# A change to a kernel

A Trainium2 kernel in raw Bass for eight cores. Each change is traced through the code before it is run; then its result is given, and at the end why.

## The inputs

From the reference program:

~~~python
kernel_name = 'mk_vit_tower_d1_tok_img768_r4_8f8e4e'
~~~

The reference program's inputs, by name, type and shape, before any split over the cores:

~~~text
x: float32 [64, 3, 224, 224]
L0_tok_W: float32 [192, 768]
L0_tok_b: float32 [192]
L0_attn_qkv_w: float32 [576, 192]
L0_attn_proj_w: float32 [192, 192]
L0_attn_proj_b: float32 [192]
L0_attn_rpe_w: float32 [16, 8]
L0_ffn_w_fc_sh: float32 [192, 192]
L0_ffn_w_proj_sh: float32 [192, 192]
L0_ffn_w1: float32 [8, 192, 192]
L0_ffn_w2: float32 [8, 192, 192]
L0_ffn_router_w: float32 [8, 192]
L0_ffn_balance_bias: float32 [8]
~~~

## The kernel

This version passes the check below. Parts that the changes do not touch are left out, as marked.

~~~python
import numpy as np
import concourse.bass as bass
from concourse import mybir
from concourse.alu_op_type import AluOpType as ALU
from contextlib import ExitStack
CORES = 8
IMAGES, CHANNELS, SIDE = 64, 3, 224
GRID = 14
PATCH = SIDE // GRID
TOKENS = GRID * GRID
C = 192
HEADS = 12
HD = C // HEADS
EXPERTS = 8
EPS = 1e-5
PAIRS = IMAGES // 2 // CORES
HALF = TOKENS // 2
TILES = 4
PT = 2 * TOKENS
# ... lines 20 to 23 left out
SLOT = 32
GROUPS = HEADS // 4
NEAR = 3
VD = C + HEADS * NEAR
HID = (EXPERTS + 1) * C
HT = (HID + 127) // 128
# ... lines 30 to 33 left out
UNITS = 2 * HEADS // 2
OGROUPS = 2 * GROUPS
PROB_BUFS = 2
SPREAD_BUFS = 4
WARMERS = 3
COPIES = 128 // EXPERTS
EARLY_GATES = 2
ALL_UNITS = PAIRS * UNITS
HEADS_IN_ALL = 2 * ALL_UNITS
SCORES, PROBT = 4, 4
# ... lines 44 to 50 stand in the diff
GATED_AT = {9: (0, 1), 10: (2, 3), 11: (4, 5), 12: (6, 7), 13: (8,), 14: (9, 10), 15: (11,)}
VECTOR_TILES = ((), (), (), (3, 5, 7, 9, 10, 11))
PASS_TILES = ((0, 1, 2, 3, 4), (5, 6, 7, 8), (9, 10, 11, 12, 13))
CHUNKS_AT = {(11, 0): ((0, 0, 0),), (12, 0): ((0, 0, 1),), (13, 0): ((0, 1, 0),), (13, 1): ((0, 1, 1),),
             (14, 0): ((1, 0, 0), (1, 0, 1)), (14, 1): ((1, 1, 0),), (15, 0): ((1, 1, 1),),
# ... lines 56 to 60 left out
SLOTS = PAIRS * UNITS + 18
# ... lines 62 to 67 left out
def buckets():
    alpha, beta, gamma = 1.9, 3.8, 15.2
    at = np.stack(np.meshgrid(np.arange(GRID), np.arange(GRID), indexing="ij"), -1).reshape(-1, 2).astype(np.float64)
    far = np.round(np.sqrt(((at[:, None] - at[None]) ** 2).sum(-1)))
    log = np.minimum(np.round(alpha + np.log(np.maximum(far, 1e-09) / alpha) / np.log(gamma / alpha) * (beta - alpha)), beta)
    b = np.where(far <= alpha, np.round(far).astype(np.int64), log.astype(np.int64))
    return b - b.min()
def window(half, bucket):
    b = buckets()[half * HALF:(half + 1) * HALF]
    cols = np.nonzero((b == bucket).any(0))[0]
    return int(cols.min()), int(cols.max()) + 1
def unit(U):
    return U // UNITS, U % UNITS // (HEADS // 2), U % (HEADS // 2)
def planned(table, S):
    return [(f, n) for f in reversed(range(PAIRS)) for n in table.get(S - UNITS * (f + 1), ())]
def qk_due(S):
    if S == 0:
        return [(0, GROUPS - 1)]
    return [((S - at) // UNITS + 1, g) for g, at in enumerate(QK_AT)
            if (S - at) % UNITS == 0 and 1 <= (S - at) // UNITS + 1 < PAIRS]
def tiles_due(S, part):
    return [(f, i) for f in reversed(range(PAIRS)) for i in TILES_AT.get((S - UNITS * (f + 1), part), ())]
# ... lines 90 to 95 left out
def chunks_due(S, part):
    return [(f, *chunk) for f in range(PAIRS - 1) for chunk in CHUNKS_AT.get((S - UNITS * (f + 1), part), ())]
def added_due(table, S):
    due = [(f, *table[S - UNITS * (f + 1)]) for f in range(PAIRS - 1) if S - UNITS * (f + 1) in table]
# ... lines 100 to 102 left out
def shared_by_parts(S, part):
    uses = [(("fc", f, i), True, True) for f, i in tiles_due(S, part)]
    uses += [(("y", f, group, b), not second, second) for f, group, b, second in chunks_due(S, part)]
    if (S, part) in PATCHES_AT:
        q, t = PATCHES_AT[S, part]
        uses.append((("tok", q, t // 2), t % 2 == 0, t % 2 == 1))
    return uses
def ring_uses(S, part):
    p, s = divmod(S, UNITS)
    f, q = p - 1, p + 1
    keys, last = [], []
    U = S - VALUE_LAG
# ... lines 115 to 127 stand in the diff
        if q < PAIRS and s == XT_AT:
            keys += [("xt", q, 0), ("xt", q, 1)]
        keys += [("qk", pair, g, i) for pair, g in qk_due(S) for i in range(2)]
        if q < PAIRS and s == V_AT[0]:
            keys.append(("v", q, 0))
    return [(key, True, True) for key in keys] + shared_by_parts(S, part) + [(key, True, True) for key in last]
def bank_plan():
    bank_of, before, last = {}, {}, {}
# ... lines 136 to 149 left out
    for S in range(SLOTS):
        for part in range(2):
            for key, opens, closes in ring_uses(S, part):
# ... lines 153 to 167 left out
def vit_kernel(nc, a, out):
# ... lines 169 to 174 left out
    with ctx:
        def sb(name, shape, dt=f32):
            return ctx.enter_context(nc.sbuf_tensor(name, shape, dt))
        def sem(name):
            return ctx.enter_context(nc.semaphore(name))
        w_tok = sb("w_tok", [128, KX, C])
        b_tok = sb("b_tok", [HALF, 1, C])
        w_qk = sb("w_qk", [128, 2, 2, 2 * GROUPS * 128], f32r)
        k_far = sb("k_far", [128, 1])
        w_vd = sb("w_vd", [128, 2, 2, VD], f32r)
        w_proj = sb("w_proj", [128, GROUPS, C])
        w_fc = sb("w_fc", [128, 2, 2, HT * 128], f32r)
        w_out = sb("w_out", [128, HT, C])
        b_rt = sb("b_rt", [HALF, TILES, EXPERTS])
# ... lines 189 to 195 stand in the diff
        h = sb("h", [HALF, PAIRS, TILES, C])
        stats = sb("stats", [HALF, 2, TILES, 6])
        moments = sb("moments", [HALF, 2, TILES, 2])
        var_eps = sb("var_eps", [HALF, 2, TILES])
        minus_mean = sb("minus_mean", [HALF, 2, TILES])
# ... lines 201 to 205 left out
        xt = sb("xt", [128, 3, PT], f32r)
        x2t = sb("x2t", [128, 3, PT], f32r)
        queries = sb("queries", [128, GROUPS, PT], f32r)
        k = sb("k", [128, 2, GROUPS, PT], f32r)
        diff = sb("diff", [HALF, TILES, HEADS * NEAR])
        v = sb("v", [HALF, TILES, HEADS, SLOT])
# ... lines 212 to 217 stand in the diff
        picked = sb("picked", [HALF, TILES, EXPERTS])
        top = sb("top", [HALF, TILES, 8])
        top_at = sb("top_at", [HALF, TILES, 8], u32)
        top_no = sb("top_no", [HALF, TILES, 8])
        kept = sb("kept", [HALF, 2, TILES, EXPERTS])
        weight_sum = sb("weight_sum", [HALF, 3, TILES])
        comb_t = sb("comb_t", [128, PT])
        late_gates = sb("late_gates", [128, RT - EARLY_GATES, PT])
        hid = sb("hid", [128, RT + SHARED, PT])
        high = sb("high", [128, PT], f32r)
# ... lines 228 to 230 left out
        early_gates = w_tok[:].rearrange("q k c -> q (k c)")[:, 0:EARLY_GATES * PT].rearrange("q (j t) -> q j t", j=EARLY_GATES)
# ... lines 232 to 238 left out
        def at(*use):
            return bank[BANK_OF[use]]
        w_tok_in, norm_w_in, qk_w_in, attn_w_in, masks_raw_in, fc_w_in, late_w_in = (
            sem("w_tok_in"), sem("norm_w_in"), sem("qk_w_in"), sem("attn_w_in"), sem("masks_raw_in"), sem("fc_w_in"), sem("late_w_in"))
        x_in = [sem(f"x_in_{t}") for t in range(TILES)]
        masks_ready, fc_high_ready, fc_low_ready = sem("masks_ready"), sem("fc_high_ready"), sem("fc_low_ready")
        warm_in, constants_set = sem("warm_in"), sem("constants_set")
        weights_split, qk_w_split, qk_w_ready, bias_w_ready, bias_w_in = (
            sem("weights_split"), sem("qk_w_split"), sem("qk_w_ready"), sem("bias_w_ready"), sem("bias_w_in"))
        tok_ready, first_h_ready, h_raw_in, h_ready = (
            sem("tok_ready"), sem("first_h_ready"), sem("h_raw_in"), sem("h_ready"))
        stats_ready, moments_ready, factors_in, rstd_ready, norm_ready, xn_written, xn_ready = (
            [sem(name + which) for which in ("_1", "_2")]
            for name in ("stats_ready", "moments_ready", "factors_in", "rstd_ready", "norm_ready", "xn_written", "xn_ready"))
        xt_ready, xt_high_in, xt_in = sem("xt_ready"), sem("xt_high_in"), sem("xt_in")
        qk_ready, qk_high_in, qk_in = sem("qk_ready"), sem("qk_high_in"), sem("qk_in")
        v_ready, diff_in, v_in = sem("v_ready"), sem("diff_in"), sem("v_in")
        scores_ready, biased, max_ready, probs_ready = (
# ... lines 257 to 263 stand in the diff
        routing = sem("routing")
        comb_ready, combt_ready, combt_in = sem("comb_ready"), sem("combt_ready"), sem("combt_in")
        gates_in = [sem(f"gates_in_{n}") for n in range(EXPERTS // 2)]
        gated_ready = sem("gated_ready")
        shared_ready, shared_relu, shared_hid = sem("shared_ready"), sem("shared_relu"), sem("shared_hid")
        fc_ready, r_ready, squared, hid_by_pool, hid_by_vector = (
            sem("fc_ready"), sem("r_ready"), sem("squared"), sem("hid_by_pool"), sem("hid_by_vector"))
        y_ready, y_in, y_stored = sem("y_ready"), sem("y_in"), sem("y_stored")
        fc_raw = hid[:].rearrange("q j t -> q (j t)")[:, 0:2 * HT * 128].rearrange("q (c n) -> q c n", c=2)
        qk_raw = probs_rows[:].rearrange("q a b c t -> q (a b c t)")[:, 0:4 * GROUPS * 128].rearrange("q (c n) -> q c n", c=2)
        masks_raw = [o[0:HALF].rearrange("q a g t -> q (a g t)")[:, 2 * VD:2 * VD + NEAR * TOKENS],
                     probs_t[:].rearrange("q u j t -> q (u j t)")[:, 0:NEAR * TOKENS]]
        w_qo = w_proj[:].rearrange("q g c -> q (g c)")[:, 0:2 * CD].rearrange("q (c n) -> q c n", c=2)
        rpe = hid[:].rearrange("q j t -> q (j t)")[:, 2 * HT * 128:2 * HT * 128 + 6 * HEADS * NEAR].rearrange("q (a c n) -> q a c n", a=3, c=2)
        rpe_m, rpe_f, rpe_d = rpe[:, 0], rpe[:, 1], rpe[:, 2]
        w_vd_in = o[:].rearrange("q a g t -> q (a g t)")[:, 0:2 * VD].rearrange("q (c n) -> q c n", c=2)
        def flat(ap):
            return ap.rearrange("q c n -> q (c n)")
        norm_loads = [(b_tok[:], a["b_tok"]), (ident[:], a["ident"]), (low_rows[:], a["low_rows"])]
# ... lines 283 to 289 stand in the diff
            kind, n = use[0], use[1:]
            if kind == "tok":
                engine.wait_ge(*((first_h_ready, n[1] + 1) if n[0] == 0 else (h_raw_in, 2 * (n[0] - 1) + n[1] + 1)))
            elif kind == "bw":
                engine.wait_ge(bias_w_in, n[0] + 1)
            elif kind == "xt":
                engine.wait_ge(xt_in, 2 * n[0] + n[1] + 1)
            elif kind == "qk":
                engine.wait_ge(qk_in, 2 * GROUPS * n[0] + 2 * n[1] + n[2] + 1)
            elif kind == "v":
                engine.wait_ge(v_in, 2 * n[0] + n[1] + 1)
            elif kind == "scores":
                engine.wait_ge(probs_ready, n[0] + 1)
            elif kind == "probst":
# ... lines 304 to 310 stand in the diff
            elif kind == "x2t":
                engine.wait_ge(x2t_in, 2 * n[0] + n[1] + 1)
            elif kind == "shared":
                engine.wait_ge(shared_relu, SHARED * n[0] + n[1] + 1)
            elif kind == "logits":
                engine.wait_ge(exp_ready, n[0] + 1)
            elif kind == "combt":
                engine.wait_ge(combt_in, n[0] + 1)
            elif kind == "y":
                engine.wait_ge(y_in, PASSES * n[0] + 2 * n[1] + n[2] + 1)
            elif by_vector(*n):
# ... lines 322 to 339 left out
        def _(sp):
# ... lines 341 to 357 left out
            load(late_loads, late_w_in)
            for q in range(2, PAIRS):
                load_x(q)
            def load_gates(f):
# ... lines 362 to 364 left out
                def rows_from(e, rows):
                    return comb_t[e:128:EXPERTS, :].unsqueeze(1).to_broadcast([COPIES, rows // COPIES, PT])
# ... lines 367 to 383 left out
        def _(pool):
            pool.memset(minus_half[:], -0.5).then_inc(constants_set, 1)
            pool.memset(one[:], 1.0).then_inc(constants_set, 1)
            pool.memset(zeros[:], 0.0).then_inc(constants_set, 1)
            pool.memset(v[:], 1.0).then_inc(constants_set, 1)
            pool.wait_ge(constants_set, 4)
            def norm_factors(which, n):
# ... lines 391 to 393 left out
                pool.tensor_tensor(neg_mean[:, which], minus_mean[:, which], rstd[:, which], ALU.mult).then_inc(norm_ready[which], 1)
            def token_bias(q, b):
# ... lines 396 to 398 left out
                pool.tensor_tensor(tiles, tiles, b_tok[:].to_broadcast([HALF, 2, C]), ALU.add).then_inc(h_ready, 1)
# ... lines 400 to 404 left out
            def shared_square(f, n):
                tile = hid[:, RT + n, :]
                pool.wait_ge(shared_relu, SHARED * f + n + 1)
                pool.tensor_tensor(tile, tile, tile, ALU.mult).then_inc(shared_hid, 1)
            def tile_squared(f, i):
# ... lines 410 to 413 left out
                pool.tensor_tensor(tile, tile, tile, ALU.mult).then_inc(squared, 1)
            def tile_gated(f, i):
# ... lines 416 to 420 left out
                pool.tensor_tensor(tile, tile, gates(i), ALU.mult).then_inc(hid_by_pool, 1)
            norm_factors(0, 0)
            pool.wait_ge(masks_raw_in, 16 * len(mask_loads))
            for half in range(2):
                pool.tensor_copy(masks[:, half].rearrange("q m t -> q (m t)"), masks_raw[half]).then_inc(masks_ready, 1)
            for S in range(SLOTS):
                p, s = divmod(S, UNITS)
                f, q = p - 1, p + 1
                if 0 <= f < PAIRS and s == X2T_AT:
# ... lines 430 to 440 left out
                if 0 <= f < PAIRS and s == HIDDEN_AT:
# ... lines 442 to 444 left out
        def _(act):
            def fc_high(j):
                cols = slice(j * 128, (j + 1) * 128)
                act.wait_ge(fc_w_in, 16)
                nc.scalar.copy(w_fc[:, 0, :, cols], fc_raw[:, :, cols]).then_inc(fc_high_ready, 1)
            def h_raw(q, b):
                act.wait_ge(tok_ready, TILES * q + 2 * b + 2)
                nc.scalar.copy(h[:, q, 2 * b:2 * b + 2, :],
                               at("tok", q, b)[0:HALF, 0:2 * C].rearrange("q (t c) -> q t c", t=2)).then_inc(h_raw_in, 1)
            def normalised(which, n, src):
# ... lines 455 to 459 left out
                elif n:
# ... lines 461 to 463 left out
                for t in range(TILES):
                    last = nc.scalar.activation(xn[:, t, 0:C], src[:, t, :], ACT.Identity, bias=neg_mean[:, which, t:t + 1],
# ... lines 466 to 468 left out
                nc.scalar.copy(xn[:, :, C:CD], xn[:, :, CLO:C]).then_inc(xn_ready[which], 1)
            def xt_out(q):
                if q > 1:
                    act.wait_ge(x2t_in, 2 * (q - 1))
                for c in range(2):
                    act.wait_ge(xt_ready, 2 * q + c + 1)
                    nc.scalar.copy(xt[:, 0, :] if c == 0 else high[:], at("xt", q, c)[:, 0:PT]).then_inc(xt_high_in, 1)
            def x2t_out(f):
                act.wait_ge(xt_in, 2 * min(f + 2, PAIRS))
                for c in range(2):
                    act.wait_ge(x2t_ready, 2 * f + c + 1)
                    nc.scalar.copy(x2t[:, 0, :] if c == 0 else high[:], at("x2t", f, c)[:, 0:PT]).then_inc(x2t_high_in, 1)
            def qk_high(q, g):
                act.wait_ge(qk_ready, 2 * GROUPS * q + 2 * g + 1)
                nc.scalar.copy(q_high[:, g, :], at("qk", q, g, 0)[:, 0:PT]).then_inc(qk_high_in, 1)
                act.wait_ge(qk_ready, 2 * GROUPS * q + 2 * g + 2)
                nc.scalar.activation(k[:, 0, g, :], at("qk", q, g, 1)[:, 0:PT], ACT.Identity,
                                     bias=k_far[:, 0:1]).then_inc(qk_high_in, 1)
            def v_out(q, b):
                act.wait_ge(v_ready, 2 * q + b + 1)
                before = UNITS * (q - 1) + UNITS // 2 * (b + 1)
                if q:
                    act.wait_ge(max_ready, 2 * before)
                    act.wait_ge(pv_done, before // 2)
                source = at("v", q, b)[0:HALF, 0:2 * VD].rearrange("q (t c) -> q t c", t=2)
                nc.scalar.copy(diff[:, 2 * b:2 * b + 2, :], source[:, :, C:VD]).then_inc(diff_in, 1)
# ... lines 495 to 500 stand in the diff
                    act.wait_ge(probst_ready, 2 * (U - PROB_BUFS + 1))
# ... lines 502 to 508 stand in the diff
                if jt == 0 and U >= SPREAD_BUFS:
                    act.wait_ge(pv_done, (U - SPREAD_BUFS) // 2 + 1)
                nc.scalar.copy(probs_t[:, U % SPREAD_BUFS, jt, :], bank[PROBT][0:HALF, 0:PT]).then_inc(probst_in, 1)
            def o_out(U):
                pair, img, hp = unit(U)
                act.wait_ge(pv_done, U // 2 + 1)
                if pair > 1:
                    act.wait_ge(proj_ready, 2 * (pair - 1))
                nc.scalar.copy(o[:, pair % 2, hp // 2, img * TOKENS:(img + 1) * TOKENS], at("out", U // 2)[:, 0:TOKENS]).then_inc(o_in, 1)
            def shared_out(f):
                hid_free(act, f, 0)
                for n in range(SHARED):
                    act.wait_ge(shared_ready, SHARED * f + n + 1)
                    if n == 0:
                        if f:
                            gates_used(act, f - 1)
                        nc.scalar.copy(logits_t, at("shared", f, n)[LAST_ROWS:LAST_ROWS + EXPERTS, 0:PT]).then_inc(logits_in, 1)
                    nc.scalar.activation(hid[:, RT + n, :], at("shared", f, n)[:, 0:PT],
                                         ACT.Relu).then_inc(shared_relu, 1)
            def tile_out(f, i):
# ... lines 529 to 532 left out
                nc.scalar.activation(hid[:, i, :], at("fc", f, i)[:, 0:PT], ACT.Relu).then_inc(r_ready, 1)
# ... lines 534 to 540 left out
            for S in range(SLOTS):
                p, s = divmod(S, UNITS)
                f, q = p - 1, p + 1
                chain = 0 <= f < PAIRS
                if S < ALL_UNITS:
                    exponentials(S, 0)
                if 0 <= S - 1 < ALL_UNITS:
                    probst_out(S - 1, 0)
                if S == 0:
                    qk_high(0, 1)
                if chain and s == LOGITS_AT:
                    act.wait_ge(logits_ready, f + 1)
                    nc.scalar.activation(sig[:, 0].rearrange("q t e -> q (t e)"),
                                         at("logits", f)[0:HALF, 0:TILES * EXPERTS], ACT.Exp, scale=-1.0).then_inc(exp_ready, 1)
                for tile in tiles_due(S, 0):
                    tile_out(*tile)
                if chain and s == X2T_AT:
# ... lines 558 to 568 left out
                if chain and s == X2T_AT:
                    x2t_out(f)
                if chain and s == HIDDEN_AT:
                    shared_out(f)
                if chain and s == COMB_AT:
# ... lines 574 to 577 left out
                    nc.scalar.copy(comb_t[:], at("combt", f)[:, 0:PT]).then_inc(combt_in, 1)
# ... lines 579 to 582 left out
                for pair, g in qk_due(S):
                    qk_high(pair, g)
# ... lines 585 to 591 left out
        def _(dve):
            def qk_weights(g):
                def of_group(ap):
                    return ap.rearrange("q c (i g n) -> q c i g n", i=2, g=GROUPS)[:, :, :, g, :]
                raw, high_part, low = of_group(qk_raw), of_group(w_qk[:, 0]), of_group(w_qk[:, 1])
                dve.wait_ge(qk_w_in, 16)
                nc.vector.tensor_scalar(raw[:, :, 0, :], raw[:, :, 0, :], HD ** -0.5, None, ALU.mult).then_inc(qk_w_split, 1)
# ... lines 599 to 602 left out
            def bias_weights():
# ... lines 604 to 606 left out
                nc.vector.tensor_scalar(rpe_d, rpe_d, HD ** -0.5, None, ALU.mult).then_inc(weights_split, 1)
            def value_weights():
                for c in range(2):
                    dve.wait_ge(bias_w_ready, c + 1)
                    nc.vector.tensor_copy(w_vd_in[:, c, C:VD], at("bw", c)[:, 0:HEADS * NEAR]).then_inc(bias_w_in, 1)
# ... lines 612 to 619 left out
            def moments_of(which, n):
# ... lines 621 to 627 left out
                nc.vector.tensor_scalar(minus_mean[:, which], moments[:, which, :, 0], -1.0, None,
                                        ALU.mult).then_inc(factors_in[which], 1)
            def low_part(out_ap, value, high):
                return nc.vector.tensor_tensor(out_ap, value, plain(high), ALU.subtract)
            def stack(out_ap, high, value, which, rows=128):
                return nc.vector.scalar_tensor_tensor(out=out_ap, in0=plain(high), scalar=low_rows[0:rows, which:which + 1],
                                                      in1=value, op0=ALU.mult, op1=ALU.add)
            def h_from(b):
                dve.wait_ge(tok_ready, 2 * b + 2)
                nc.vector.tensor_tensor(
                    h[:, 0, 2 * b:2 * b + 2, :], at("tok", 0, b)[0:HALF, 0:2 * C].rearrange("q (t c) -> q t c", t=2),
                    b_tok[:].to_broadcast([HALF, 2, C]), ALU.add).then_inc(first_h_ready, 1)
            def xt_stacks(q):
                dve.wait_ge(xt_high_in, 2 * q + 1)
                low_part(xt[:, 1, :], at("xt", q, 0)[:, 0:PT], xt[:, 0, :]).then_inc(xt_in, 1)
                dve.wait_ge(xt_high_in, 2 * q + 2)
                stack(xt[:, 2, :], high[:], at("xt", q, 1)[:, 0:PT], LOW_CHI).then_inc(xt_in, 1)
            def qk_low(q, g):
                n = 2 * GROUPS * q + 2 * g
                dve.wait_ge(qk_high_in, n + 1)
                stack(queries[:, g, :], q_high[:, g, :], at("qk", q, g, 0)[:, 0:PT], LOW_HD).then_inc(qk_in, 1)
                dve.wait_ge(qk_high_in, n + 2)
                dve.wait_ge(qk_in, n + 1)
                nc.vector.scalar_tensor_tensor(out=k[:, 1, g, :], in0=at("qk", q, g, 1)[:, 0:PT], scalar=k_far[:, 0:1],
                                               in1=plain(k[:, 0, g, :]), op0=ALU.add, op1=ALU.subtract).then_inc(qk_in, 1)
            def bias(U, e):
                pair, img, hp = unit(U)
                done = 2 * U + e
                scores = at("scores", done)
                dve.wait_ge(scores_ready, U + 1)
                if hp == 0 and e == 0:
                    dve.wait_ge(diff_in, 2 * pair + img + 1)
                for i, m in enumerate((2, 1, 0)):
                    for half in range(2):
                        lo, hi = window(half, m)
                        if i:
                            dve.wait_ge(biased, 6 * done + 2 * i + half - 1)
                        of = (2 * hp + e) * NEAR + m
                        sc = scores[0:HALF, half * TOKENS + lo:half * TOKENS + hi]
                        nc.vector.scalar_tensor_tensor(
                            out=sc, in0=masks[:, half, m, lo:hi],
                            scalar=diff[:, 2 * img + half, of:of + 1], in1=sc,
                            op0=ALU.mult, op1=ALU.add).then_inc(biased, 1)
            def row_max(U, e):
                dve.wait_ge(biased, 12 * U + 6 * e + 6)
                if U >= PROB_BUFS:
                    dve.wait_ge(probs_ready, 2 * (U - PROB_BUFS) + e + 1)
                nc.vector.tensor_reduce(neg_max[:, U % PROB_BUFS, e, :],
# ... lines 676 to 686 stand in the diff
                nc.vector.tensor_tensor(rows, at("proj", f, b)[0:HALF, 0:2 * C].rearrange("q (t c) -> q t c", t=2),
                                        rows, ALU.add).then_inc(h2_ready, 1)
                dve.wait_ge(h2_ready, 2 * f + b + 1)
                statistics(1, h[:, f], b)
            def x2t_stacks(f):
                dve.wait_ge(x2t_high_in, 2 * f + 1)
                low_part(x2t[:, 1, :], at("x2t", f, 0)[:, 0:PT], x2t[:, 0, :]).then_inc(x2t_in, 1)
                dve.wait_ge(x2t_high_in, 2 * f + 2)
                stack(x2t[:, 2, :], high[:], at("x2t", f, 1)[:, 0:PT], LOW_CHI).then_inc(x2t_in, 1)
            def route(f):
# ... lines 697 to 705 left out
                then(nc.vector.reciprocal(sig[:, 2], sig[:, 1]))
                then(nc.vector.tensor_tensor(picked[:], sig[:, 2], b_rt[:], ALU.add), ahead_of_max=True)
# ... lines 708 to 714 left out
                for best in range(2):
                    last = nc.vector.tensor_tensor(hot[:, best], expert_no[:],
                                                   top_no[:, :, best:best + 1].to_broadcast([HALF, TILES, EXPERTS]),
# ... lines 718 to 720 left out
                then(nc.vector.tensor_tensor(kept[:, 1], kept[:, 0], sig[:, 2], ALU.mult))
                then(nc.vector.tensor_reduce(weight_sum[:, 0], kept[:, 1], AX.X, ALU.add))
                then(nc.vector.tensor_scalar(weight_sum[:, 1], weight_sum[:, 0], 1e-20, None, ALU.add))
                nc.vector.reciprocal(weight_sum[:, 2], weight_sum[:, 1]).then_inc(comb_ready, 1)
                dve.wait_ge(comb_ready, 2 * f + 1)
                dve.wait_ge(xt_ready, 2 * min(f + 3, PAIRS))
                nc.vector.tensor_tensor(comb[:], kept[:, 1].unsqueeze(2).to_broadcast([HALF, TILES, COPIES, EXPERTS]),
                                        weight_sum[:, 2].unsqueeze(2).unsqueeze(3).to_broadcast([HALF, TILES, COPIES, EXPERTS]),
                                        ALU.mult).then_inc(comb_ready, 1)
            def gated_square(f, i):
                value, tile = at("fc", f, i)[:, 0:PT], hid[:, i, :]
# ... lines 732 to 734 left out
                nc.vector.scalar_tensor_tensor(out=tile, in0=value, scalar=0.0, in1=gates(i),
                                               op0=ALU.max, op1=ALU.mult).then_inc(gated_ready, 1)
                dve.wait_ge(gated_ready, RT * f + i + 1 - relus(f, i + 1))
                nc.vector.tensor_tensor(tile, value, tile, ALU.mult).then_inc(hid_by_vector, 1)
            def pass_added(f, group, b):
                rows = h[:, f, 2 * b:2 * b + 2, :]
# ... lines 741 to 746 left out
                nc.vector.tensor_tensor(y[:, 2 * b:2 * b + 2, :] if last else rows,
                                        at("y", f, group, b)[0:HALF, 0:2 * C].rearrange("q (t c) -> q t c", t=2),
                                        rows, ALU.add).then_inc(y_in, 1)
            def last_y_out():
                f = PAIRS - 1
                dve.wait_ge(y_stored, 2 * 16 * f)
                for b in range(2):
                    dve.wait_ge(y_ready, PASSES * f + b + 1)
                    nc.vector.tensor_tensor(y[:, 2 * b:2 * b + 2, :],
                                            at("last y", b)[0:HALF, 0:2 * C].rearrange("q (t c) -> q t c", t=2),
# ... lines 757 to 773 left out
            dve.wait_ge(masks_ready, 2)
            for S in range(SLOTS):
                p, s = divmod(S, UNITS)
                f, q = p - 1, p + 1
                chain = 0 <= f < PAIRS
# ... lines 779 to 789 stand in the diff
                    h2_from(f, 1)
                    moments_of(1, f)
                if chain and s == X2T_AT + 1:
                    x2t_stacks(f)
                if q < PAIRS and s == XT_AT + 2:
                    xt_stacks(q)
                if chain and s == LOGITS_AT + 1:
                    route(f)
                if added_due(ADDED_FIRST_AT, S):
                    pass_added(*added_due(ADDED_FIRST_AT, S))
# ... lines 800 to 806 stand in the diff
                    statistics(0, h[:, q], 0)
                    statistics(0, h[:, q], 1)
                    moments_of(0, q)
                if chain and s == PROJ_AT:
                    h2_from(f, 0)
# ... lines 812 to 818 left out
        def _(pe):
            def taken(*use):
                if BEFORE[use]:
                    emptied(pe, BEFORE[use])
                return at(*use)
            def bias_weights():
                pe.wait_ge(weights_split, 2)
                for c in range(2):
                    to = taken("bw", c)
                    for kt, kn in ((0, CLO), (1, CHI)):
                        last = nc.tensor.matmul(to[:, 0:HEADS * NEAR], w_qo[0:kn, kt, c * 128:(c + 1) * 128],
                                                rpe_d[0:kn, kt, :], start=kt == 0, stop=kt == 1)
                    last.then_inc(bias_w_ready, 1)
            def transposes(name, n, ready):
                for c in range(2):
                    to = taken(name, n, c)
                    for t in range(TILES):
                        last = nc.tensor.transpose(to[:, t * HALF:(t + 1) * HALF],
                                                   xn[:, t, c * 128:(c + 1) * 128], ident[0:HALF, 0:HALF])
                    last.then_inc(ready, 1)
            def channels(out_ap, w, xs, stationary_x):
                terms = ((w(0, 0), xs(0), 128), (w(0, 0), xs(1), 128), (w(1, 0), xs(0), 128),
                         (w(0, 1), xs(2), 128), (w(1, 1), xs(2), 128))
                for i, (wa, xa, rows) in enumerate(terms):
                    left, right = (xa, wa) if stationary_x else (wa, xa)
                    last = nc.tensor.matmul(out_ap, left[0:rows], right[0:rows], start=i == 0, stop=i == len(terms) - 1)
                return last
            def patch_products(q, t):
                pe.wait_ge(x_in[t], 16 * q + 16)
                to = taken("tok", q, t // 2) if t % 2 == 0 else at("tok", q, t // 2)
                for kt in range(KX):
                    last = nc.tensor.matmul(to[0:HALF, (t % 2) * C:(t % 2 + 1) * C],
# ... lines 851 to 855 left out
            def qk_products(q, g):
# ... lines 857 to 860 left out
                for i in range(2):
                    cols = slice((i * GROUPS + g) * 128, (i * GROUPS + g + 1) * 128)
                    channels(taken("qk", q, g, i)[:, 0:PT], lambda part, c: w_qk[:, part, c, cols],
                             lambda n: xt[:, n, :], False).then_inc(qk_ready, 1)
            def v_products(q, b):
                pe.wait_ge(xt_in, 2 * q + 2)
                to = taken("v", q, b)
                for t in (2 * b, 2 * b + 1):
                    last = channels(to[0:HALF, (t % 2) * VD:(t % 2 + 1) * VD], lambda part, c: w_vd[:, part, c],
                                    lambda n: xt[:, n, t * HALF:(t + 1) * HALF], True)
                last.then_inc(v_ready, 1)
            def scores(U):
                pair, img, hp = unit(U)
                to = [taken("scores", 2 * U + e) for e in range(2)]
                g, slot = divmod(2 * hp, 4)
                if img == 0:
                    pe.wait_ge(qk_in, 2 * GROUPS * pair + 2 * g + 2)
                both = [slice((slot + e) * SLOT, (slot + e + 1) * SLOT) for e in range(2)]
                keys = slice(img * TOKENS, (img + 1) * TOKENS)
                for half in range(2):
                    rows = slice(img * TOKENS + half * HALF, img * TOKENS + (half + 1) * HALF)
                    for part in range(2):
                        for e in range(2):
                            last = nc.tensor.matmul(to[e][0:HALF, half * TOKENS:(half + 1) * TOKENS], queries[both[e], g, rows],
                                                    k[both[e], part, g, keys], start=part == 0, stop=part == 1)
                last.then_inc(scores_ready, 1)
            def probs_transposed(U, jt):
                if jt == 0:
                    pe.wait_ge(probs_ready, 2 * U + 2)
                to = taken("probst", U, jt)
                for e in range(2):
                    for half in range(2):
                        first = e * TOKENS + half * HALF
                        last = nc.tensor.transpose(to[0:HALF, first:first + HALF],
                                                   probs[:, U % PROB_BUFS, e, half, jt * HALF:(jt + 1) * HALF],
                                                   ident[0:HALF, 0:HALF])
                last.then_inc(probst_ready, 1)
            def values(U):
                pair, img, hp = unit(U)
                pe.wait_ge(probst_in, 2 * U + 2)
                if hp == 1:
                    pe.wait_ge(v_in, 2 * pair + img + 1)
                to = taken("out", U // 2)
                for jt in range(2):
                    for n in range(4):
                        last = nc.tensor.matmul(
                            to[n * SLOT:(n + 1) * SLOT, 0:TOKENS], v[:, 2 * img + jt, 2 * hp - 2 + n, :],
# ... lines 908 to 918 stand in the diff
                for t in (2 * b, 2 * b + 1):
                    for g in range(GROUPS):
                        last = nc.tensor.matmul(to[0:HALF, (t % 2) * C:(t % 2 + 1) * C],
                                                o[:, f % 2, g, t * HALF:(t + 1) * HALF], w_proj[:, g, :],
                                                start=g == 0, stop=g == GROUPS - 1)
                last.then_inc(proj_ready, 1)
            def first_product(to, j):
                return channels(to[:, 0:PT], lambda part, c: w_fc[:, part, c, j * 128:(j + 1) * 128], lambda n: x2t[:, n, :], False)
            def shared_products(f):
# ... lines 928 to 930 left out
                for n, j in enumerate(SHARED_ORDER):
                    first_product(taken("shared", f, n), j).then_inc(shared_ready, 1)
            def logits_transposed(f):
                pe.wait_ge(logits_in, f + 1)
                to = taken("logits", f)
                for t in range(TILES):
                    last = nc.tensor.matmul(to[0:HALF, t * EXPERTS:(t + 1) * EXPERTS],
                                            logits_t[:, t * HALF:(t + 1) * HALF],
                                            ident[LAST_ROWS:LAST_ROWS + EXPERTS, LAST_ROWS:LAST_ROWS + EXPERTS],
                                            start=True, stop=True)
                last.then_inc(logits_ready, 1)
            def gates_transposed(f):
                pe.wait_ge(comb_ready, 2 * f + 2)
                to = taken("combt", f)
                for t in range(TILES):
                    last = nc.tensor.transpose(to[:, t * HALF:(t + 1) * HALF],
                                               comb[:, t].rearrange("q a e -> q (a e)"), ident[0:HALF, 0:HALF])
                last.then_inc(combt_ready, 1)
            def tile_products(f, i):
                first_product(taken("fc", f, i), i).then_inc(fc_ready, 1)
            def second_operands(f, n):
# ... lines 952 to 957 left out
                return hid[:, RT + n if shared else j, :], w_out[:, j, :]
            def second_chunk(f, group, b, second):
                to = at("y", f, group, b) if second else taken("y", f, group, b)
                t = 2 * b + second
                for i, n in enumerate(PASS_TILES[group]):
                    tile, weights = second_operands(f, n)
                    last = nc.tensor.matmul(to[0:HALF, second * C:(second + 1) * C], tile[:, t * HALF:(t + 1) * HALF], weights,
# ... lines 965 to 967 left out
            def last_second_products(tiles):
                operands = [(n, *second_operands(PAIRS - 1, n)) for n in tiles]
                for b in range(2):
                    to = taken("last y", b) if 0 in tiles else at("last y", b)
                    if 0 in tiles:
                        for part in range(4):
                            nc.tensor.matmul(to[0:HALF, part * C // 2:(part + 1) * C // 2], zeros[:, 0:HALF], zeros[:, 0:C // 2],
                                             start=part == 0, stop=False)
                    for n, tile, weights in operands:
                        for t in (2 * b, 2 * b + 1):
                            last = nc.tensor.matmul(to[0:HALF, (t % 2) * C:(t % 2 + 1) * C], tile[:, t * HALF:(t + 1) * HALF],
                                                    weights, start=False, stop=n == HT - 1 and t % 2 == 1)
                    if HT - 1 in tiles:
                        last.then_inc(y_ready, 1)
            def short_products(S):
# ... lines 983 to 991 stand in the diff
                        pe.wait_ge(xn_ready[1], f + 1)
                        transposes("x2t", f, x2t_ready)
                    if s == HIDDEN_AT:
                        shared_products(f)
                    if s == COMB_AT:
# ... lines 997 to 1001 left out
                for pair, g in qk_due(S):
                    qk_products(pair, g)
# ... lines 1004 to 1006 left out
            for n in range(WARMERS):
                nc.tensor.matmul(bank[0][:, 0:PT], late_gates[:, 0, 0:128], late_gates[:, 0, :], start=True, stop=True)
# ... lines 1009 to 1020 left out
            for S in range(SLOTS):
# ... lines 1022 to 1025 left out
                if 0 <= S // UNITS - 1 < PAIRS and S % UNITS == PROJ_AT:
                    projection(S // UNITS - 1, 0)
                if 0 <= S // UNITS - 1 < PAIRS and S % UNITS == LOGITS_AT:
                    logits_transposed(S // UNITS - 1)
                for tile in tiles_due(S, 0):
                    tile_products(*tile)
                for chunk in chunks_due(S, 0):
# ... lines 1033 to 1040 stand in the diff
                    values(S - VALUE_LAG)
                short_products(S)
                for tile in tiles_due(S, 1):
                    tile_products(*tile)
                for chunk in chunks_due(S, 1):
                    second_chunk(*chunk)
# ... lines 1047 to 1050 left out
def lay_out(i):
    f = np.float32
    def two(w):
        return np.ascontiguousarray(np.stack([w[:CLO], np.concatenate([w[CLO:], w[CLO:]])], 1))
    r = {}
    x = i["x"].reshape(CORES * PAIRS, 2, CHANNELS, GRID, PATCH, GRID, PATCH).transpose(0, 2, 4, 6, 1, 3, 5)
    r["x"] = np.ascontiguousarray(x.reshape(CORES, PAIRS, KX, 128, TILES, HALF).transpose(0, 1, 3, 4, 2, 5))
    r["w_tok"] = np.ascontiguousarray(i["L0_tok_W"].T.reshape(KX, 128, C).transpose(1, 0, 2))
    r["b_tok"] = np.ascontiguousarray(np.broadcast_to(i["L0_tok_b"], (HALF, 1, C)))
    w = i["L0_attn_qkv_w"]
    qk = w[:2 * C].T.reshape(C, 2 * GROUPS, 4, HD)
    r["w_qk"] = two(np.concatenate([qk, qk], -1).reshape(C, -1)).reshape(128, -1)
    r["w_qo"] = two(np.concatenate([w[:C], w[:C, CLO:]], 1))
    r["w_v"] = two(np.ascontiguousarray(w[2 * C:].T))
    rpe = i["L0_attn_rpe_w"]
    near, far = np.zeros((HEADS, HD, HEADS, NEAR), f), np.zeros((HEADS, HD, HEADS, NEAR), f)
    k_far = np.ascontiguousarray(np.broadcast_to(rpe[:, NEAR], (4, 2, HD)))
    for n in range(HEADS):
        near[n, :, n, :] = rpe[:, :NEAR]
        far[n, :, n, :] = rpe[:, NEAR:NEAR + 1]
    r["rpe_m"], r["rpe_f"] = two(near.reshape(C, -1)), two(far.reshape(C, -1))
    r["k_far"] = k_far.reshape(128, 1)
    proj = np.zeros((GROUPS, 4, SLOT, C), f)
# ... lines 1074 to 1083 stand in the diff
    fc[:, HID:HID + EXPERTS] = i["L0_ffn_router_w"].T
    r["w_fc"] = two(fc).reshape(128, -1)
    wo = np.zeros((HT * 128, C), f)
    wo[:EXPERTS * C] = i["L0_ffn_w2"].reshape(EXPERTS * C, C)
    wo[EXPERTS * C:HID] = i["L0_ffn_w_proj_sh"]
    r["w_out"] = np.ascontiguousarray(wo.reshape(HT, 128, C).transpose(1, 0, 2))
    r["b_rt"] = np.ascontiguousarray(np.broadcast_to(i["L0_ffn_balance_bias"], (HALF, TILES, EXPERTS)))
    b = buckets().reshape(2, HALF, TOKENS)
    r["masks"] = np.ascontiguousarray(np.stack([b == m for m in range(NEAR)], 2).transpose(1, 0, 2, 3).reshape(HALF, 2, -1).astype(f))
    r["ident"] = np.eye(128, dtype=f)
    row = np.arange(128)
    low = [row >= CHI, row % SLOT >= HD]
    r["low_rows"] = np.where(np.stack(low, 1), -1.0, 0.0).astype(f)
    r["expert_no"] = np.ascontiguousarray(np.broadcast_to(np.arange(EXPERTS, dtype=f), (HALF, TILES, EXPERTS)))
    return r
def kernel(**inputs):
    import concourse.bacc as bacc
    from concourse.bass_utils import run_bass_kernel_spmd
    arrays = lay_out({k: np.asarray(v) for k, v in inputs.items()})
# ... lines 1103 to 1105 left out
    args = {k[3:]: nc.dram_tensor(k, v.shape, mybir.dt.from_np(v.dtype), kind="ExternalInput").ap()
            for k, v in per_core[0].items()}
    out = nc.dram_tensor("out", (PAIRS, TILES, HALF, C), mybir.dt.float32, kind="ExternalOutput").ap()
    vit_kernel(nc, args, out)
    got = run_bass_kernel_spmd(nc, per_core, core_ids=list(range(CORES)))
    return np.concatenate([got.results[c]["out"].reshape(IMAGES // CORES, TOKENS, C) for c in range(CORES)])
~~~

## The check

Each version is built for the chip and then run in the instruction-level simulator with its race detector on. The run must end, and the outputs must be finite and agree with the reference within bounds. A version can fail by a data race, a semaphore race, a deadlock, NaN or inf, wrong values, a read of memory that it has not written, or a refusal by the build. The simulator fills memory that was never written with NaN and refuses most reads of bytes that still belong to an earlier tile.

## Change 1, to the kernel above

~~~diff
--- before.py
+++ after.py
@@ -44,7 +44,7 @@
 RING, WIDE_RING, WIDE_FROM = (5, 6, 7), (5, 6, 7, 2, 3, 4), ALL_UNITS + 4
 Y_LAST = (0, 1)
 VALUE_LAG = 2
-SUMS_AT, SUMS_LAST_AT, PROJ_AT, X2T_AT, HIDDEN_AT, LOGITS_AT, COMB_AT = 0, 2, 3, 4, 5, 6, 7
+INV_AT, INV_LAST_AT, PROJ_AT, X2T_AT, HIDDEN_AT, LOGITS_AT, COMB_AT = 0, 2, 3, 4, 5, 6, 7
 TILES_AT = {(6, 0): (0,), (6, 1): (1,), (7, 0): (2, 3), (7, 1): (4,), (8, 0): (5,), (9, 0): (6, 7), (10, 0): (8,), (11, 0): (9,),
             (12, 0): (10,), (12, 1): (11,)}
 SQUARED_AT = {7: (0, 1), 8: (2, 3, 4), 9: (5,), 10: (6, 7), 11: (8,), 12: (9,), 13: (10, 11)}
@@ -115,13 +115,13 @@
     if part and 0 <= U < ALL_UNITS and U % 2:
         keys.append(("out", U // 2))
     if 0 <= f < PAIRS:
-        chain = {(SUMS_AT, 1): [("sums", f, 0), ("sums", f, 1)],
+        chain = {(INV_AT, 1): [("inv", f, 0), ("inv", f, 1)],
                  (PROJ_AT, 0): [("proj", f, 0)], (PROJ_AT, 1): [("proj", f, 1)],
                  (X2T_AT, 1): [("x2t", f, 0), ("x2t", f, 1)], (HIDDEN_AT, 1): [("shared", f, n) for n in range(SHARED)],
                  (LOGITS_AT, 0): [("logits", f)], (COMB_AT, 1): [("combt", f)]}
         keys += chain.get((s, part), [])
-        if (s, part) == (SUMS_LAST_AT, 0):
-            last.append(("sums", f, 2))
+        if (s, part) == (INV_LAST_AT, 0):
+            last.append(("inv", f, 2))
     if part:
         if p < PAIRS and s == V_AT[1]:
             keys.append(("v", p, 1))
@@ -189,7 +189,6 @@
         masks = sb("masks", [HALF, 2, NEAR, TOKENS], mybir.dt.uint8)
         ident = sb("ident", [128, 128])
         low_rows = sb("low_rows", [128, 2])
-        sum_rows = sb("sum_rows", [128, 128])
         expert_no = sb("expert_no", [HALF, TILES, EXPERTS])
         one = sb("one", [HALF, 1])
         x = sb("x", [128, TILES, KX, HALF])
@@ -212,6 +211,8 @@
         zeros = sb("zeros", [1, 128])
         probs_rows = sb("probs", [128, PROB_BUFS, 2, 2, TOKENS])
         neg_max = sb("neg_max", [HALF, PROB_BUFS, 2, 2])
+        prob_sum = sb("prob_sum", [HALF, 2, TILES, HEADS])
+        inv_sum = sb("inv_sum", [HALF, 2, TILES, HEADS])
         probs_t = sb("probs_t", [HALF, SPREAD_BUFS, 2, 2 * TOKENS])
         o = sb("o", [128, 2, GROUPS, PT])
         routes = sb("routes", [HALF, 5, TILES, EXPERTS])
@@ -257,7 +258,7 @@
             sem("scores_ready"), sem("biased"), sem("max_ready"), sem("probs_ready"))
         probst_ready, probst_in = sem("probst_ready"), sem("probst_in")
         pv_done, o_in = sem("pv_done"), sem("o_in")
-        sums_ready, inverse_in, o_normed = sem("sums_ready"), sem("inverse_in"), sem("o_normed")
+        inv_ready, inv_spread, o_normed = sem("inv_ready"), sem("inv_spread"), sem("o_normed")
         proj_ready, h2_ready = sem("proj_ready"), sem("h2_ready")
         x2t_ready, x2t_high_in, x2t_in, logits_in, logits_ready, exp_ready = (
             sem("x2t_ready"), sem("x2t_high_in"), sem("x2t_in"), sem("logits_in"), sem("logits_ready"), sem("exp_ready"))
@@ -283,7 +284,7 @@
         attn_loads = [(rpe_m, a["rpe_m"]), (rpe_f, a["rpe_f"]), (w_qo, a["w_qo"]), (k_far[:], a["k_far"]),
                       (w_vd_in[:, :, 0:C], a["w_v"])]
         mask_loads = [(masks_raw[half], a["masks"][:, half]) for half in range(2)]
-        late_loads = [(sum_rows[:], a["sum_rows"]), (expert_no[:], a["expert_no"]), (w_proj[:], a["w_proj"]), (b_rt[:], a["b_rt"]), (w_out[:], a["w_out"])]
+        late_loads = [(expert_no[:], a["expert_no"]), (w_proj[:], a["w_proj"]), (b_rt[:], a["b_rt"]), (w_out[:], a["w_out"])]
         def plain(ap):
             return ap.bitcast(f32)
         def emptied(engine, use):
@@ -304,7 +305,7 @@
                 engine.wait_ge(probst_in, 2 * n[0] + n[1] + 1)
             elif kind == "out":
                 engine.wait_ge(o_in, n[0] + 1)
-            elif kind == "sums":
+            elif kind == "inv":
                 engine.wait_ge(o_normed, GROUPS * n[0] + n[1] + 1)
             elif kind == "proj":
                 engine.wait_ge(h2_ready, 2 * n[0] + n[1] + 1)
@@ -495,6 +496,7 @@
                 nc.scalar.copy(v[:, 2 * b:2 * b + 2, :, 0:HD],
                                source[:, :, 0:C].rearrange("q t (n d) -> q t n d", d=HD)).then_inc(v_in, 1)
             def exponentials(U, e):
+                pair, img, hp = unit(U)
                 scores = at("scores", 2 * U + e)
                 act.wait_ge(max_ready, 2 * U + e + 1)
                 if e == 0 and U >= PROB_BUFS:
@@ -502,7 +504,8 @@
                 for half in range(2):
                     last = nc.scalar.activation(
                         probs[:, U % PROB_BUFS, e, half, :], scores[0:HALF, half * TOKENS:(half + 1) * TOKENS], ACT.Exp,
-                        bias=neg_max[:, U % PROB_BUFS, e, half:half + 1])
+                        bias=neg_max[:, U % PROB_BUFS, e, half:half + 1],
+                        accum_out=prob_sum[:, pair % 2, 2 * img + half, 2 * hp + e:2 * hp + e + 1])
                 last.then_inc(probs_ready, 1)
             def probst_out(U, jt):
                 act.wait_ge(probst_ready, 2 * U + jt + 1)
@@ -676,11 +679,10 @@
                                         at("scores", 2 * U + e)[0:HALF, 0:PT].rearrange("q (i t) -> q i t", i=2), AX.X, ALU.max,
                                         negate=True).then_inc(max_ready, 1)
             def o_norm(f, g):
-                dve.wait_ge(sums_ready, GROUPS * f + g + 1)
-                sums, rows = at("sums", f, g)[:, 0:PT], o[:, f % 2, g, :]
-                nc.vector.reciprocal(sums, sums).then_inc(inverse_in, 1)
-                dve.wait_ge(inverse_in, GROUPS * f + g + 1)
-                nc.vector.tensor_tensor(rows, rows, sums, ALU.mult).then_inc(o_normed, 1)
+                dve.wait_ge(inv_spread, GROUPS * f + g + 1)
+                rows = o[:, f % 2, g, :]
+                dve.wait_ge(o_in, OGROUPS * f + GROUPS + g + 1)
+                nc.vector.tensor_tensor(rows, rows, at("inv", f, g)[:, 0:PT], ALU.mult).then_inc(o_normed, 1)
             def h2_from(f, b):
                 dve.wait_ge(proj_ready, 2 * f + b + 1)
                 rows = h[:, f, 2 * b:2 * b + 2, :]
@@ -779,11 +781,14 @@
                 if S < ALL_UNITS:
                     bias(S, 0)
                     row_max(S, 0)
+                if chain and s == INV_AT:
+                    dve.wait_ge(probs_ready, 2 * UNITS * (f + 1))
+                    nc.vector.reciprocal(inv_sum[:, f % 2], prob_sum[:, f % 2]).then_inc(inv_ready, 1)
                 if S == 0:
                     qk_low(0, 1)
                 for pair, g in qk_due(S - 1):
                     qk_low(pair, g)
-                if chain and s == SUMS_AT + 1:
+                if chain and s == INV_AT + 1:
                     o_norm(f, 0)
                     o_norm(f, 1)
                 if chain and s == PROJ_AT + 1:
@@ -800,7 +805,7 @@
                 if S < ALL_UNITS:
                     bias(S, 1)
                     row_max(S, 1)
-                if chain and s == SUMS_LAST_AT:
+                if chain and s == INV_LAST_AT:
                     o_norm(f, 2)
                 if q < PAIRS and s == LN1_AT:
                     dve.wait_ge(h_ready, 2 * q)
@@ -908,11 +913,14 @@
                             probs_t[:, (U - 1 + n // 2) % SPREAD_BUFS, jt, n % 2 * TOKENS:(n % 2 + 1) * TOKENS],
                             start=jt == 0, stop=jt == 1)
                 last.then_inc(pv_done, 1)
-            def sums_spread(f, g):
-                pe.wait_ge(o_in, OGROUPS * f + GROUPS + g + 1)
-                if g == 0:
-                    pe.wait_ge(late_w_in, 16 * len(late_loads))
-                nc.tensor.matmul(taken("sums", f, g)[:, 0:PT], sum_rows[:], o[:, f % 2, g, :], start=True, stop=True).then_inc(sums_ready, 1)
+            def inverse_spread(f, g):
+                pe.wait_ge(inv_ready, f + 1)
+                to = taken("inv", f, g)
+                for t in range(TILES):
+                    last = nc.tensor.transpose(to[:, t * HALF:(t + 1) * HALF],
+                                               inv_sum[:, f % 2, t, 4 * g:4 * g + 4].unsqueeze(2).to_broadcast([HALF, 4, SLOT]),
+                                               ident[0:HALF, 0:HALF])
+                last.then_inc(inv_spread, 1)
             def projection(f, b):
                 pe.wait_ge(o_normed, GROUPS * (f + 1))
                 to = taken("proj", f, b)
@@ -983,9 +991,9 @@
                 p, s = divmod(S, UNITS)
                 f, q = p - 1, p + 1
                 if 0 <= f < PAIRS:
-                    if s == SUMS_AT:
-                        sums_spread(f, 0)
-                        sums_spread(f, 1)
+                    if s == INV_AT:
+                        inverse_spread(f, 0)
+                        inverse_spread(f, 1)
                     if s == PROJ_AT:
                         projection(f, 1)
                     if s == X2T_AT:
@@ -1033,8 +1041,8 @@
                     second_chunk(*chunk)
                 if (S, 0) in PATCHES_AT:
                     patch_products(*PATCHES_AT[S, 0])
-                if 0 <= S // UNITS - 1 < PAIRS and S % UNITS == SUMS_LAST_AT:
-                    sums_spread(S // UNITS - 1, 2)
+                if 0 <= S // UNITS - 1 < PAIRS and S % UNITS == INV_LAST_AT:
+                    inverse_spread(S // UNITS - 1, 2)
                 if 0 <= S - 1 < ALL_UNITS:
                     probs_transposed(S - 1, 1)
                 if 0 <= S - VALUE_LAG < ALL_UNITS and (S - VALUE_LAG) % 2:
@@ -1074,10 +1082,6 @@
     proj[:, :, :HD] = i["L0_attn_proj_w"].T.reshape(GROUPS, 4, HD, C)
     proj[0, 0, HD] = i["L0_attn_proj_b"]
     r["w_proj"] = np.ascontiguousarray(proj.reshape(GROUPS, 128, C).transpose(1, 0, 2))
-    sums = np.zeros((4, SLOT, 4, SLOT), f)
-    for n in range(4):
-        sums[n, HD, n, :] = 1.0
-    r["sum_rows"] = sums.reshape(128, 128)
     fc = np.zeros((C, HT * 128), f)
     fc[:, :EXPERTS * C] = i["L0_ffn_w1"].transpose(1, 0, 2).reshape(C, EXPERTS * C)
     fc[:, EXPERTS * C:HID] = i["L0_ffn_w_fc_sh"]
~~~

### Trace

1. Hunks in order.
- Constants: `SUMS_AT, SUMS_LAST_AT` become `INV_AT, INV_LAST_AT`, still 0 and 2.
- `ring_uses`: key "sums" becomes "inv", with the same places and count.
- SBUF: `sum_rows` [128,128] is removed; `prob_sum` and `inv_sum`, [98,2,4,12] each, are added.
- Semaphores: `inv_ready`, `inv_spread` replace `sums_ready`, `inverse_in`.
- `late_loads`: five entries become four.
- `emptied`: the kind is renamed and still waits on `o_normed`.
- `exponentials`: `unit(U)` and an `accum_out` are added.
- `o_norm`: new waits, and no reciprocal in PSUM.
- DVE loop: a reciprocal at s = 0.
- PE: `sums_spread` becomes `inverse_spread`, four transposes, and the waits on `o_in` and `late_w_in` go.
- PE call sites are renamed.
- `lay_out`: `sum_rows` is dropped.

2. Ring keys. Is any bank assignment shifted? "inv" (f,0), (f,1) sit at (0, part 1) and (f,2) in `last` at (2, part 0). PE calls them in `short_products` at s = 0 and before `probs_transposed(S - 1, 1)` at s = 2, as before. `o_normed` still rises three times per pair, so `GROUPS * n[0] + n[1] + 1` is 1, 2, 3 for f = 0 and 22, 23, 24 for f = 7 if PAIRS = 64/2/8 = 4 were larger; the correct last pair is f = 3, giving 10, 11, 12. The counts match.

3. Space: `sum_rows` took 512 B per partition; the two new tensors take 2*4*12*4 = 384 B each, 768 B in all. Growth is 256 B, and the full total cannot be formed from the printed lines.

4. `accum_out` indices. For U = 0: pair 0, img 0, hp 0, so tiles 0 and 1, column 0 for e = 0. For U = 7: img 1, hp 1, tiles 2 and 3, columns 2 and 3. For U = 47: pair 3 (buffer 1), img 1, hp 5, columns 10 and 11. Every one of the 4*12 entries is written once per pair. Rows are the 98 queries of that half, which matches `t * HALF` in the token order. The Trainium skill's ScalarE page gives ACTIVATE an accumulator output with PSUM input and pointer bias. Each half has its own destination.

5. Is the reciprocal ahead of its data? `dve.wait_ge(probs_ready, 2 * UNITS * (f + 1))` is 24 for f = 0 and 96 for f = 3. `last.then_inc(probs_ready, 1)` fires twice per unit, 24 per pair. At 24, U = 11 with e = 1 is done. In DVE order this wait is at S = 12, after `row_max(11, 1)` in slot 11, so the maximum that ACT needs was already produced. Some ACT lines for that slot are left out, so this is judged only on the printed operations, which show no cycle.

6. Buffer reuse. Pair 2 overwrites `prob_sum[:, 0]` at U = 24, after `max_ready` 49. That increment comes from DVE in slot 24, long after the pair 0 reciprocal in slot 12; VectorE is strict FIFO. The second reciprocal into `inv_sum[:, 0]` is at slot 36, after `o_norm(0, 2)` waited for `inv_spread` 3. PE has finished reading by then. Reuse holds.

7. `inverse_spread`. `inv_ready` is f + 1 with one increment per pair. For g = 2 the input is heads 8 to 11, each repeated 32 times: a [98, 4, 32] view, 128 columns, giving a [128, 98] output per tile. Four outputs fill 392 fp32 columns, 1568 B, inside one 2 KiB bank. Head 4g + n lands on rows 32n to 32n+31, matching `to[n * SLOT:(n + 1) * SLOT...]` in `values`. Is the zero-step, three-dimensional stationary view legal? The dimensions after the partition are element steps, which the operand encoding carries; whether the builder's transpose accepts the shape is not shown. It stays a small refusal risk.

8. `o_norm`. It needs both ACT's `o` and PE's inverse. `inv_spread` reaches 3f + g + 1. `o_in` must reach 6f + 3 + g + 1: for f = 0, g = 0 that is 4, made by `o_out` of U = 7 (U // 2 = 3), the second image's group 0. For g = 2 it is 6, from U = 11, whose `values` is issued in slot 13, before `o_norm(0, 2)` in slot 14. The product has one PSUM input and one SBUF input, both starting at partition 0. The row HD carries the sum from the ones in `v`, so after the product it is 1 and the bias row of `w_proj` still works.

9. Waits that left with the removed block. The `o_in` wait moved to DVE, and `projection` is reached through `o_normed`. The other was:
`if g == 0: pe.wait_ge(late_w_in, 16 * len(late_loads))`.
Who needs it now? `late_loads` still holds `(w_proj[:], a["w_proj"])`, written by DMA under `late_w_in`. `projection` reads `w_proj[:, g, :]` in its matmuls, and its only own wait is `pe.wait_ge(o_normed, GROUPS * (f + 1))`, plus the bank release in `taken`. The old wait on PE at slot 12 covered the first read in slot 15. Now nothing printed between them waits on `late_w_in`.

10. Does another chain cover it? `o_normed` comes from DVE, which waits on `inv_spread` (PE) and `o_in` (ACT). `inv_spread` follows `inv_ready` and so `probs_ready`; `o_in` follows `pv_done`. None of the printed lines in these chains waits on `late_w_in`. `emptied` for the bank's former use waits for compute only. The routing part (DVE) and `second_operands` (PE) may wait in left-out lines, but the first of each runs after slot 15. PE's lines before its loop and at the head of each slot are also left out; a wait there would have made the removed one redundant.

11. Could elapsed time stand for the order? The Trainium skill's DMA page says only the full semaphore count shows that all data landed. Fifteen slots of work may let the load finish, but that is no edge. `w_qo` being an alias of `w_proj` makes SP hold the load until `bw` is used; that orders the load's start, not its end, against `projection`.

12. Weighing. Sums, indices, reuse and semaphore counts close. The ranking puts first a possibly unordered pair: DMA write of `w_proj` under `late_w_in` against PE's read in `projection(0, 0)` at slot 15. Second, much weaker, is a refusal of the broadcast transpose operand. The forecast is a data race on `w_proj`.

Verdict before the run: it fails with a data race (chance of passing: 17 in 100).

### Result

The version was refused by the build.

~~~text
AssertionError: matmul: the stationary operand (lhsT) lowers to [[96, 98], [1, 4], [0, 32]], which must be a [K, M] pattern with exactly one free dimension (got 3 dims including the partition dim); slice or rearrange lhsT so its free dims merge (the compiler back end: "RHS AP can only have one free dimension")
  line 823, in vit_kernel: @block.tensor
  line 1050, in _: short_products(S)
  line 995, in short_products: inverse_spread(f, 0)
  line 920, in inverse_spread: last = nc.tensor.transpose(to[:, t * HALF:(t + 1) * HALF],
~~~

## Trying a fix

Step 7 named this operand as a refusal risk: `[[96, 98], [1, 4], [0, 32]]` is its four heads repeated 32 times, two free dimensions where the stationary operand may have one. One head alone gives `[0, 32]`. The wait of step 9 is restored in `projection`, since no printed line waits on `late_w_in`.

~~~diff
--- before.py
+++ after.py
@@ -918,9 +918,12 @@
                 to = taken("inv", f, g)
                 for t in range(TILES):
-                    last = nc.tensor.transpose(to[:, t * HALF:(t + 1) * HALF],
-                                               inv_sum[:, f % 2, t, 4 * g:4 * g + 4].unsqueeze(2).to_broadcast([HALF, 4, SLOT]),
-                                               ident[0:HALF, 0:HALF])
+                    for n in range(4):
+                        last = nc.tensor.matmul(to[n * SLOT:(n + 1) * SLOT, t * HALF:(t + 1) * HALF],
+                                                inv_sum[:, f % 2, t, 4 * g + n:4 * g + n + 1].to_broadcast([HALF, SLOT]),
+                                                ident[0:HALF, 0:HALF], start=True, stop=True)
                 last.then_inc(inv_spread, 1)
             def projection(f, b):
+                if b == 0:
+                    pe.wait_ge(late_w_in, 16 * len(late_loads))
                 pe.wait_ge(o_normed, GROUPS * (f + 1))
                 to = taken("proj", f, b)
~~~

Each matmul has 98 rows and 32 stationary columns and writes one 32-partition quadrant, the shape `values` already uses. Sixteen of them fill 128 by 392, and one increment per group keeps `inv_spread` unchanged. No SBUF is added. `late_w_in` reaches 64 from four loads before `w_proj` is read. What remains is a refusal of a zero-step stationary operand, the growth of 256 B, and the unseen handling of `accum_out`; these weigh less than the cured refusal. Chance of passing: 77 in 100.

The patched version passed the check.

The run confirms that a zero step alone in the stationary operand builds, and that the counts, `accum_out` and the space pass too; the patched version was not run on a chip. The patch cures the refusal. It gives up one transpose per tile for four matmuls, so each group takes sixteen instructions. The wait on `late_w_in` was not tested alone, so no run shows whether left-out PE lines already held one.

## Why change 1 failed

The rule comes from the message: the stationary operand must be a [K, M] pattern with exactly one free dimension. Two free dimensions that each count more than one merge only where the outer step equals the inner count times the inner step, and 32 * 0 is not 1. Before the change `sums_spread` passed `sum_rows[:]`, a plain two-dimensional tile. Its wait on `late_w_in` also stood on PE ahead of the first read of `w_proj`.

On a chip. The build refuses this version, so no program exists and nothing reaches a chip.

The trace in hindsight. Step 7 went wrong in its weighing. It asked whether the stationary view was legal, and argued that the dimensions after the partition are element steps, "which the operand encoding carries". That shows that a general operand can be encoded, not that the stationary operand may have two free dimensions. The step then called it "a small refusal risk". The printed code gave a warning: the other transposes pass plain slices or flatten first, as in `comb[:, t].rearrange("q a e -> q (a e)")`, and this view cannot be flattened.

Steps 9 to 11 named a suspected second fault, the lost wait on `late_w_in` before `w_proj` is read; PE lines that are left out could still hold such a wait. No run tests this suspicion, since the build stopped first and the patched version waits in `projection` at b = 0 for each pair. Step 12 ranked it above the refusal, though a build refusal comes before any race can be detected.

To carry over. When a change feeds a transpose or matmul a view with several free dimensions as the stationary operand, broadcast or not, write out its steps and counts and check that the free dimensions merge into one; where both counts are above one, a zero inner step under a nonzero outer step does not.
